# A change to a kernel

A Trainium2 kernel in raw Bass. Each change is traced through the code before it is run; then its result is given, and at the end why.

## The kernel

This version passes the check below. Parts that the changes do not touch are left out, as marked.

~~~python
import concourse.bass as bass
from concourse import mybir
from contextlib import ExitStack, contextmanager
import numpy as np
F32=mybir.dt.float32; F16=mybir.dt.float16; U32=mybir.dt.uint32
ALU=mybir.AluOpType; ACT=mybir.ActivationFunctionType; AX=mybir.AxisListType
NB, NT, KC = 8, 256, 4
DT=0.01; S=1024.0; SW=64.0; US=1.0/(S*SW)
@contextmanager
def cleared(nc, sems):
    yield
    nc.clear_and_free_semaphores(sems)
    nc.all_engine_barrier()
def phase_semaphores(nc, stack):
    own=[]
    stack.enter_context(cleared(nc,own))
    def sem(name):
        own.append(nc.alloc_semaphore(name=name))
        return own[-1]
    return sem
class Chain:
    def __init__(self, eng, sem, base): self.eng, self.sem, self.base, self.n = eng, sem, base, 0
    def did(self, ins):
        self.n += 1; ins.then_inc(self.sem, 1); return self.n
    def after(self, n): self.eng.wait_ge(self.sem, self.base + n)
    def step(self, ins): self.after(self.did(ins))
# ... lines 27 to 29 left out
def consts(nc, K):
    sb=K.sb
    K.ident=sb('ident',[128,128]); K.tri=sb('tri',[128,128]); K.ones=sb('ones',[128,128]); K.iota8=sb('iota8',[128,8])
    s=K.sem('s_consts')
    with nc.Block() as b:
        @b.gpsimd
        def _(e):
            G=nc.gpsimd
            G.memset(K.ident[:],0.0).then_inc(s,1)
            G.memset(K.tri[:],1.0).then_inc(s,1)
            G.memset(K.ones[:],1.0).then_inc(s,1)
            G.iota(K.iota8[:],pattern=[[1,8]],base=0,channel_multiplier=0,allow_small_or_imprecise_dtypes=True).then_inc(s,1)
# ... lines 42 to 48 stand in the diff
        NP=4
        x=side.rearrange('p (i n) -> p i n',n=512); wqk=sb('a_wqk',[128,2,2,64]); wv=sb('a_wv',[128,2,16]); wor=sb('a_wor',[128,16,256]); wos=sb('a_wos',[128,256]); pc=sb('a_pc',[128,4])
        cm=sb('a_cm',[128,4,512]); CB=sb('a_CB',[128,512]); warm=sb('a_warm',[128,8])
        QA=sb('a_QA',[128,2,512]); KA=sb('a_KA',[128,2,512]); QM=sb('a_QM',[128,512]); V4=sb('a_V4',[128,2,4,2,64]); NM=sb('a_NM',[128,4,128])
        PT=sb('a_PT',[128,4,2,512]); CS=sb('a_CS',[128,2,512]); RS=sb('a_RS',[128,2,512]); RV=sb('a_RV',[128,512]); CT=sb('a_CT',[128,2,512])
        ps=[c.enter_context(nc.psum_tensor(f'a_ps{i}',[128,512],F32)) for i in range(8)]
        psE=ps[0:2]; psX=ps[2:4]; psP,psC,psN,psV=ps[4:8]
        s_w=sem('a_w'); s_cm=sem('a_cm'); s_xp=[sem(f'a_x{i}') for i in range(NP)]; s_p=sem('a_p'); s_qk=sem('a_qk'); s_vt=sem('a_vt'); s_v4=sem('a_v4'); s_z=sem('a_z'); s_wos=sem('a_wos'); s_wr=sem('a_wsum'); s_m=sem('a_m')
        s_X=sem('a_X'); s_mx=sem('a_mx'); s_nt=sem('a_nt'); s_qm=sem('a_qm'); s_L=sem('a_L'); s_e=sem('a_e'); s_c=sem('a_c'); s_cs=sem('a_cs'); s_rs=[sem(f'a_rs{i}') for i in range(2)]; s_rc=sem('a_rc'); s_rv=sem('a_rv'); s_ct=sem('a_ct')
        s_o=[sem(f'a_o{i}') for i in range(2)]; s_oc=[sem(f'a_oc{i}') for i in range(2)]
        b_=c.enter_context(nc.Block())
        @b_.sync
        def _(e):
            e.dma_start(x[:,0:4],x_nat[:,0:4]).then_inc(s_xp[0],16)
            for t,d in ((wqk[:],wqk_d),(wv[:],wv_d),(pc[:],pc_d)): e.dma_start(t,d).then_inc(s_w,16)
            for hh in range(2): e.dma_start(cm[hh*64:hh*64+64],cond_row.rearrange('(n h) s -> h n s',h=2)[hh].partition_broadcast(64)).then_inc(s_cm,16)
            for n in range(1,NP): e.dma_start(x[:,4*n:4*n+4],x_nat[:,4*n:4*n+4]).then_inc(s_xp[n],16)
            for o in (0,64): e.dma_start(wor[o:o+16],wo_d).then_inc(s_wos,16)
            e.dma_start(XT[:],xT_d).then_inc(s_res,16)
            for n in range(NP):
                e.wait_ge(s_cs,n+1)
                if n>=2: e.wait_ge(s_rv,n-1)
# ... lines 71 to 76 stand in the diff
        @b_.tensor
        def _(e):
            def proj(n):
# ... lines 80 to 88 left out
            def proj_v(n,kc):
# ... lines 90 to 94 left out
                if kc==3: i.then_inc(s_vt,1)
# ... lines 96 to 121 left out
            def outputs(n):
                e.wait_ge(s_ct,n+1); e.wait_ge(s_e,8*min(n+2,NP)); e.wait_ge(s_mx,8*min(n+3,NP))
                for step in range(4):
                    bank=(psE,psX)[step%2]
                    for hh in range(2):
                        o=hh*64
                        if step>=2: e.wait_ge(s_oc[hh],4*n+step-1)
                        if step<2:
                            for i in range(2):
                                sc=step*2+i
                                j=T.matmul(bank[hh][:,i*256:(i+1)*256],CT[o:o+16,n%2,sc*128:(sc+1)*128],wos[o:o+16,:],start=True,stop=True)
                        else: j=T.matmul(bank[hh][:,:],wos[o:o+16,(step-2)*128:(step-1)*128],CT[o:o+16,n%2,:],start=True,stop=True)
                        j.then_inc(s_o[hh],1)
# ... lines 135 to 137 left out
            for n in range(NP):
                more=n+1<NP
# ... lines 140 to 150 left out
                if more: scan(n+1,2)
                context(n,1)
                scores(n,3)
# ... lines 154 to 161 stand in the diff
            b=2*n+hh; src=((psE,psX)[step%2])[hh]
            if step<2: op(C0T[:,2*step:2*step+2,b*256:(b+1)*256],src[:,:].rearrange('p (h t) -> p h t',h=2)).then_inc(s_oc[hh],1)
            else: op(C0N[:,b*2+step-2,:],src[:,:]).then_inc(s_oc[hh],1)
        @b_.scalar
        def _(e):
            A.activation(warm[:],K.iota8[:],ACT.Exp)
            def evac_v(n):
                e.wait_ge(s_vt,n+1)
                if n>=2: e.wait_ge(s_c,(n-2)*4+4)
                else: e.wait_ge(s_z,3)
                A.activation(V4[:,n%2,:,:,0:16],psV[:,0:128].rearrange('p (k h v) -> p k h v',k=4,h=2),ACT.Copy).then_inc(s_v4,1)
# ... lines 173 to 177 left out
            def evac_c(n):
                e.wait_ge(s_c,n*4+4)
                if n>=2: e.wait_ge(s_ct,n-1); e.wait_ge(s_rs[n%2],n//2*32)
                A.activation(CS[:,n%2,:],psC[:,:],ACT.Copy).then_inc(s_cs,1)
            act=lambda o,i: A.activation(o,i,ACT.Copy)
            evac_v(0)
            for n in range(NP):
                more=n+1<NP
                if n>=1: evac_c(n-1)
# ... lines 187 to 195 stand in the diff
            G.memset(V4[:],1.0).then_inc(s_z,1)
            G.memset(RS[:],1.0).then_inc(s_z,1)
            e.wait_ge(s_wos,32); e.wait_ge(s_z,3)
            for k,j in enumerate((8,4,2,1)):
                for o in (0,64):
                    if k+o>0: e.wait_ge(s_wr,2*k+o//64)
                    dst=wor[o:o+16,0:j,:] if j>1 else wos[o:o+16,:].unsqueeze(1)
                    G.tensor_tensor(dst,wor[o:o+16,0:j,:],wor[o:o+16,j:2*j,:],ALU.add).then_inc(s_wr,1)
            for n in range(NP):
# ... lines 205 to 209 left out
        def _(e):
# ... lines 211 to 230 left out
            def recip(n):
                e.wait_ge(s_rs[n%2],n//2*32+32)
                V.reciprocal(RS[:,n%2,:],RS[:,n%2,:]).then_inc(s_rc,1)
                e.wait_ge(s_rc,n+1)
                if n>=1: e.wait_ge(s_ct,n)
                V.tensor_tensor(RV[:],RS[:,n%2,:],cm[:,n,:],ALU.mult).then_inc(s_rv,1)
            cp=lambda o,i: V.tensor_copy(o,i)
            rows_q(0); rows_k(0)
            for qc in range(4): maximum(0,qc)
            for n in range(NP):
                more=n+1<NP
                if more: rows_q(n+1); rows_k(n+1)
                rows_m(n)
                if more:
                    for qc in range(4):
                        maximum(n+1,qc)
# ... lines 247 to 254 stand in the diff
def route(nc, ch, e, K, L, r, s_d, s_exp):
    V=nc.vector; n=L.shape[1]
    up=lambda a: bc(a[:].unsqueeze(2),[128,n,8])
    io=bc(K.iota8[:].unsqueeze(1),[128,n,8])
    ch.step(V.tensor_reduce(r.mx[:],L,AX.X,ALU.max))
    ch.step(V.tensor_tensor(r.d[:],L,up(r.mx),ALU.subtract))
# ... lines 261 to 263 left out
    ch.step(V.tensor_tensor(r.m[:],r.m[:],io,ALU.add))
    ch.step(V.tensor_reduce(r.idx[:],r.m[:],AX.X,ALU.min))
    ch.step(V.tensor_scalar(r.idx[:],r.idx[:],8.0,None,ALU.add))
    ch.step(V.tensor_tensor(r.oh[:],io,up(r.idx),ALU.is_equal))
    e.wait_ge(s_exp,1)
    ch.step(V.tensor_reduce(r.gate[:],r.ex[:],AX.X,ALU.add))
    ch.step(V.reciprocal(r.gate[:],r.gate[:]))
# ... lines 271 to 282 stand in the diff
        s_w=sem('m_w'); s_wt=[sem(f'm_wt{i}') for i in range(2)]; s_l=sem('m_l'); s_lc=sem('m_lc'); s_lt=sem('m_lt'); s_ch=sem('m_ch'); s_d=sem('m_d'); s_exp=sem('m_exp')
        s_cum=sem('m_cum'); s_idx=sem('m_idx'); s_zero=sem('m_zero'); s_zf=sem('m_zf'); s_sc=sem('m_sc')
        s_up=sem('m_up'); s_silu=sem('m_silu'); s_h=sem('m_h'); s_dn=sem('m_dn'); s_dnc=sem('m_dnc')
        s_xr=sem('m_xr'); s_xt=sem('m_xt'); s_xtc=sem('m_xtc'); s_oe=sem('m_oe'); s_g=[sem(f'm_g{i}') for i in range(16)]; s_gs=sem('m_gs'); s_gt=sem('m_gt'); s_gc=sem('m_gc'); s_ws=[sem(f'm_ws{i}') for i in range(2)]
        V=nc.vector; A=nc.scalar; T=nc.tensor
        NBLK=4
        MS=[128]*5+[64]
        b_=c.enter_context(nc.Block())
# ... lines 291 to 297 stand in the diff
            e.dma_start(xd.rearrange('(r p) n -> p r n',p=128),zero.unsqueeze(1).to_broadcast([128,16,512])).then_inc(s_zf,16)
            def weights(ex,par):
                e.dma_start(w13[par],w13_d[ex]).then_inc(s_ws[par],16)
                e.dma_start(w2[par][:,0:5,:],w2a_d[ex]).then_inc(s_ws[par],16)
                e.dma_start(w2[par][0:64,5,:],w2b_d[ex]).then_inc(s_ws[par],16)
# ... lines 303 to 312 left out
            e.dma_start(wm.rearrange('p (d n) -> p d n',d=4),wih_d).then_inc(s_gw,16)
        @b_.gpsimd
        def _(e):
            e.wait_ge(s_zf,16)
            e.wait_ge(s_idx,2)
            for i in range(16):
                e.indirect_dma_start(xd,IND(sc[:,i:i+1],0),C0N[:,i,:],None,bounds_check=2047,oob_is_err=False).then_inc(s_sc,16)
            e.wait_ge(s_sc,256)
            with looped(e,0,8) as ex:
                e.wait_ge(s_xt, ex)
                e.dma_start(xr[:],xd.rearrange('(r s p) n -> r p s n',p=128,s=2)[ex]).then_inc(s_xr,16)
            e.wait_ge(s_oe,256)
            for i in range(16):
                e.indirect_dma_start(C0N[:,i,:],None,oe,IND(ga[:,i:i+1],0),bounds_check=2047,oob_is_err=False).then_inc(s_g[i],16)
# ... lines 327 to 340 stand in the diff
                    st=m%2; a,bb=ps[st*2],ps[st*2+1]
                    if m<5 and not (isinstance(u0,int) and u0+m<2): e.wait_ge(s_h, u0+m-1)
                    for half,dst in ((0,a),(1,bb)):
                        if m==4 and half==1: e.wait_ge(s_h, u0+4)
# ... lines 345 to 351 stand in the diff
                for dc in range(4):
                    dst=ps[4+dc%2]
                    if dc==0: e.wait_ge(s_dnc, k*4)
                    if dc>=2: e.wait_ge(s_dnc, k*4+dc-1)
                    for m,M in enumerate(MS):
                        i=T.matmul(dst[:,:],w2[1][0:M,m,dc*128:(dc+1)*128],hT[0:M,m,:],start=m==0,stop=m==5)
# ... lines 358 to 361 left out
            T.matmul(ps[6][:,0:128],K.tri[:],oh,start=True,stop=False,skip_group_check=True)
# ... lines 363 to 391 left out
            for g in range(16):
                e.wait_ge(s_gs,g+1)
                if g>=4: e.wait_ge(s_gc,g-3)
                for d in range(4):
                    i=T.transpose(ps[g%4][:,d*128:(d+1)*128],C0N[:,g,d*128:(d+1)*128],K.ident[:])
# ... lines 397 to 405 stand in the diff
                for m,M in enumerate(MS):
                    st=m%2
                    e.wait_ge(s_up,u0+m+1)
                    if not (isinstance(u0,int) and u0+m<2): e.wait_ge(s_h,u0+m-1)
                    A.activation(sA[0:M,st,0:n],ps[st*2][0:M,0:n],ACT.Silu).then_inc(s_silu,1)
# ... lines 411 to 413 left out
            def evac_x():
                A.activation(XdT[:,0:2,:].rearrange('p d n -> p (d n)'),ps[6][:,:],ACT.Copy)
                A.activation(XdT[:,2:4,:].rearrange('p d n -> p (d n)'),ps[7][:,:],ACT.Copy).then_inc(s_xtc,1)
            evac_x()
            def expert(ex,last):
# ... lines 419 to 422 left out
                for s in range(2):
                    e.wait_ge(s_dn,ex*2+16+s+1)
                    e.wait_ge(s_oe,ex*32)
                    A.activation(ob[s],ps[4+s][:,:],ACT.Copy).then_inc(s_dnc,1)
                    e.wait_ge(s_dnc,ex*2+16+s+1)
                    e.dma_start(oe.rearrange('(r s p) n -> r s p n',p=128,s=2)[ex,s],ob[s]).then_inc(s_oe,16)
            with looped(e,0,7) as ex: expert(ex,False)
            expert(7,True)
            for g in range(16):
                e.wait_ge(s_g[g],16)
                A.activation(C0N[:,g,:],C0N[:,g,:],ACT.Copy,scale=gk[:,g:g+1]).then_inc(s_gs,1)
# ... lines 434 to 439 stand in the diff
            route(nc,ch,e,K,ps[7][:,0:128].rearrange('p (i x) -> p i x',x=8),r,s_d,s_exp)
            V.tensor_copy(r.mx[:],r.idx[:]).then_inc(s_idx,1)
            def hs(u0,n):
                for m,M in enumerate(MS):
                    st=m%2
                    e.wait_ge(s_silu,u0+m+1)
                    V.tensor_tensor(hT[0:M,m,0:n],sA[0:M,st,0:n],ps[st*2+1][0:M,0:n],ALU.mult).then_inc(s_h,1)
            def shared(k):
                hs(k*6,512)
                for dc in range(4):
                    e.wait_ge(s_dn,k*4+dc+1)
                    V.tensor_tensor(XT[:,dc,bass.ds(k*512,512)],XT[:,dc,bass.ds(k*512,512)],ps[4+dc%2][:,:],ALU.add).then_inc(s_dnc,1)
# ... lines 452 to 467 left out
            for g in range(16):
                e.wait_ge(s_gt,g+1)
                dst=XT[:,:,g*128:(g+1)*128]
                V.tensor_tensor(dst,dst,ps[g%4][:,:].rearrange('p (d n) -> p d n',d=4),ALU.add).then_inc(s_gc,1)
def gates(nc, K, XT, GRZ, HQ, wih, s_gw, whi, wlo, chi, clo, bhn, whh_d, bih_d, bhh_d, wT_d):
    with ExitStack() as c:
        sb=lambda n,s,d=F32: c.enter_context(nc.sbuf_tensor(n,s,d)); sem=phase_semaphores(nc,c)
        V=nc.vector; A=nc.scalar; T=nc.tensor
        wc=sb('g_wc',[128,4,512]); bgi=sb('g_bgi',[128,12]); bhh=sb('g_bhh',[128,12])
        ps=[c.enter_context(nc.psum_tensor(f'w_ps{i}',[128,512],F32)) for i in range(8)]
        s_w=sem('w_in'); s_wc=sem('w_chunk'); s_gi=sem('w_gi'); s_gc=sem('w_gc'); s_sp=sem('w_split'); s_b=sem('w_bias')
# ... lines 479 to 488 left out
        def _(e):
            e.wait_ge(s_gw,16)
# ... lines 491 to 499 left out
        def _(e):
            e.wait_ge(s_b,2)
            with looped(e,0,4) as k:
                for m in range(12):
                    dst=GRZ[:,m,bass.ds(k*2,2),:] if m<8 else HQ[:,m-8,bass.ds(k*2,2),:]
                    e.wait_ge(s_gi, k*12+m+1)
                    A.activation(dst.rearrange('p b t -> p (b t)'),ps[m%4][:,:],ACT.Identity,bias=bgi[:,m:m+1]).then_inc(s_gc,1)
        @b_.vector
        def _(e):
            e.wait_ge(s_w,32)
            V.tensor_tensor(bgi[:,0:8],bgi[:,0:8],bhh[:,0:8],ALU.add).then_inc(s_b,1)
            V.tensor_copy(m4(bhn[:]),bc(bhh[:,8:12].unsqueeze(2),[128,4,8])).then_inc(s_b,1)
            for i in range(4):
# ... lines 513 to 516 left out
                e.wait_ge(s_sp,i*3+1)
                V.scalar_tensor_tensor(wc[:],wc[:],SW,hi,ALU.mult,ALU.subtract).then_inc(s_sp,1)
                e.wait_ge(s_sp,i*3+2)
# ... lines 520 to 526 stand in the diff
        V=nc.vector; G=nc.gpsimd; A=nc.scalar; T=nc.tensor
        c0=sb('s_c0',[128,32]); warm=sb('s_warm',[128,32])
        hl=sb('g_hl',[128,KC,2,NB],F16); HS=sb('g_HS',[128,2,KC,TL,NB])
        b1=sb('g_b1',[128,32]); hn=sb('g_hn',[128,32]); a1=sb('g_a1',[128,2,32]); ar_=sb('g_ar',[128,32]); az=sb('g_az',[128,32])
        rg=sb('g_r',[128,32]); zg=sb('g_z',[128,32]); tq=sb('g_t',[128,32]); w=sb('g_w',[128,32]); n=sb('g_n',[128,32]); dd=sb('g_d',[128,32]); mm_=sb('g_m',[128,32]); hS=sb('g_hS',[128,32])
        wb=wm[:,0:2048].rearrange('p (d n) -> p d n',d=4); bb=sb('l_bb',[128,4]); ar=wm[:,2048:2592].rearrange('p (d n) -> p d n',d=4); bw=wm[:,2592:3104]
# ... lines 533 to 536 left out
        bi=sb('k_bias',[128,32]); D=sb('k_D',[128,32]); E0=sb('k_E0',[128,32]); G0=sb('k_G0',[128,32]); AQ=sb('k_AQ',[128,2,32]); AP=sb('k_AP',[128,32]); B0=sb('k_B',[128,2,32])
# ... lines 538 to 540 left out
        s_c=sem('in_cond'); s_lw=sem('in_lora'); s_i=sem('init')
        g_hi=sem('g_hi'); g_lo=sem('g_lo'); g_mm=[sem(f'g_mm_{x}') for x in 'rzn']; g_ar=sem('g_ar'); g_az=sem('g_az'); g_sr=sem('g_sr'); g_sz=sem('g_sz'); g_w=sem('g_w'); g_th=sem('g_tanh'); g_hS=sem('g_hS'); g_h=sem('g_h')
        l_h=sem('l_h'); l_ht=sem('l_ht'); l_tr=sem('l_tr'); l_hm=sem('l_hm'); l_o=sem('l_o'); l_x=sem('l_x')
        k_q=sem('k_q'); k_q0=sem('k_q0'); k_hi=sem('k_hi'); k_t=sem('k_tanh'); k_sq=sem('k_sq'); k_lo=sem('k_lo'); k_mm=sem('k_mm'); k_p=sem('k_p'); k_u=sem('k_u'); k_out=sem('k_out'); k_D=sem('k_D'); k_aq=sem('k_aq'); k_ap=sem('k_ap'); s_d=sem('dve')
# ... lines 545 to 551 left out
        hh=h*EPS/6
# ... lines 553 to 564 left out
        def _(e):
# ... lines 566 to 582 left out
            def experts(s):
# ... lines 584 to 586 left out
                if i<2:
                    if i==0:
                        e.wait_ge(g_h,TL*(j+1))
# ... lines 590 to 594 left out
                if 2<=i<10:
                    for u in (2*(i-2),2*(i-2)+1):
                        dc,d=u//4,u%4
                        T.matmul(pso[:,dc*128:(dc+1)*128],wb[:,d,dc*128:(dc+1)*128],hs[:,d,:],start=u==0,stop=False,skip_group_check=True)
                if i==4:
                    e.wait_ge(l_ht,j+1)
                    T.transpose(pst[:,0:128],ht[:],K.ident[:]).then_inc(l_tr,1)
                if i in (10,11):
# ... lines 603 to 605 left out
                    if i==11: x.then_inc(l_o,1)
# ... lines 607 to 616 left out
        def _(e):
# ... lines 618 to 639 left out
            for t in range(NT):
                s=t+LEAD
                for k in range(4):
# ... lines 643 to 648 left out
                    if k==0:
                        A.activation(AQ[:,0,:],q[:,0,:],ACT.Copy,scale=h*a*EPS-1).then_inc(k_aq,1)
                        A.activation(AQ[:,1,:],q[:,0,:],ACT.Copy,scale=cC).then_inc(k_aq,1)
                        e.wait_ge(k_p,t+1)
                        A.activation(AP[:],p[:],ACT.Copy,scale=1-BETA*hh*cG).then_inc(k_ap,1)
# ... lines 654 to 658 left out
        def _(e):
            def drive(t):
                if t%TL==0: e.wait_ge(l_x,4*(t//TL+1))
                if t>0: e.wait_ge(k_u,t)
                G.tensor_tensor(m4(D[:]),XT[:,:,:,t],m4(bi[:]),ALU.add).then_inc(k_D,1)
# ... lines 664 to 675 left out
        def _(e):
# ... lines 677 to 725 left out
            def experts(s,part):
                j,i=s//TL-1,s%TL
                if j<0 or j>=NT//TL: return
                if i==2 and part==0:
                    e.wait_ge(l_h,j+1)
                    at['mx']=ch.did(V.tensor_reduce(mx[:],psh[:,128:136],AX.X,ALU.max))
                elif i==2:
                    ch.after(at['mx'])
                    at['mk']=ch.did(V.scalar_tensor_tensor(mk[:],psh[:,128:136],mx[:,0:1],io[:],ALU.is_ge,ALU.mult))
                elif i==3 and part==0:
                    ch.after(at['mk'])
                    at['ix']=ch.did(V.tensor_reduce(ix[:],mk[:],AX.X,ALU.min))
# ... lines 738 to 746 stand in the diff
            V.tensor_copy(hl[:,:,0,:],m4(c0[:])).then_inc(g_hi,1)
            V.tensor_scalar(bi[:],bi[:],-SHIFT,None,ALU.add).then_inc(s_i,1)
            V.tensor_scalar(io[:],K.iota8[:],-8.0,None,ALU.add).then_inc(s_i,1)
            low(0)
            e.wait_ge(s_i,2)
            V.tensor_copy(io16[:].rearrange('p (x r) -> p x r',r=16),bc(io[:].unsqueeze(2),[128,8,16])).then_inc(s_i,1)
# ... lines 753 to 848 left out
def retrieve_experts(nc, K, XT, HQ, wm, mem, s_pw, rows_d, bup_d, bdn_d, wqr_d, keys_d, de_d, ue_d):
    with ExitStack() as c:
        sb=lambda n,s,d=F32: c.enter_context(nc.sbuf_tensor(n,s,d)); sem=phase_semaphores(nc,c)
        V=nc.vector; A=nc.scalar; T=nc.tensor; G=nc.gpsimd
        NS, NTL = 8, 16
# ... lines 854 to 856 left out
        R=sb('r_mem',[128,4096]); HF=HQ.rearrange('p d n -> p (d n)')
        hT=R[:,0:4096].rearrange('p (k n) -> p k n',k=2); U=wm[:,0:4096].rearrange('p (m n) -> p m n',m=16)
        kbd=R[:,0:1024].rearrange('p (m a n) -> p m a n',a=2,n=64); keys=R[:,1024:1536].rearrange('p (m n) -> p m n',n=64)
        Zs=[x.rearrange('p (t c) -> p t c',c=32) for x in (wm[:,0:4096],mem[:,8192:12288])]
        Ws=[x.rearrange('p (c t) -> p c t',t=128) for x in (wm[:,0:4096],R[:,0:4096])]
        A1=mem[:,12288:14336].rearrange('p (j c) -> p j c',c=32); rB=mem[:,14336:16384].bitcast(F16)
# ... lines 863 to 868 stand in the diff
        CR=sb('p_cr',[128,2,3,64]); r16=sb('p_r16',[128,2,64],F16); PM=sb('p_pm',[128,16,3,64]); z=sb('e_z',[128,64]); zw=sb('e_zw',[128,2,64])
        bank=lambda n: c.enter_context(nc.psum_tensor(n,[128,512],F32))
        psu=[bank('p_up0'),bank('p_up1')]; psd=bank('p_dn'); pss=[[bank(f'p_sim{i}{j}') for j in range(2)] for i in range(2)]; psq=bank('p_pq')
        psz=[psu[0],psu[1],psd]; pst=pss[0]; psw=[psu,pss[1]]; pso=[psd,psq]
        s_w=sem('p_w'); s_kw=sem('p_keys'); s_kb=sem('p_kbd'); s_io=sem('p_iota'); s_m=sem('p_mm'); s_mc=sem('p_mc')
        s_u=sem('p_up'); s_uc=sem('p_uc'); s_h=sem('p_h'); s_hc=sem('p_hc'); s_sim=sem('p_sim'); s_simr=sem('p_simr'); s_d=sem('p_d'); s_ex=sem('p_ex'); s_cr=sem('p_cr'); s_r=sem('p_r'); s_rd=[sem(f'p_rd{i}') for i in range(2)]; s_pq=sem('p_pq'); s_pm=sem('p_pm'); s_ch=sem('p_dve')
        s_de=[sem(f'p_de{i}') for i in range(4)]; s_rb=[sem(f'e_rb{i}') for i in range(2)]; s_bt=sem('e_bt'); s_z=sem('e_dense'); s_zc=sem('e_dense_out'); s_t=sem('e_picked'); s_pr=sem('e_prod'); s_red=sem('e_red'); s_zw=sem('e_zw'); s_wt=sem('e_weight')
        s_ue=[sem(f'e_ue{i}') for i in range(8)]; s_bp=sem('e_bp'); s_aw=sem('e_aw'); s_W=sem('e_spread'); s_wc=sem('e_spread_out'); s_o=sem('e_out'); s_x=sem('e_x')
        b_=c.enter_context(nc.Block())
        @b_.sync
        def _(e):
# ... lines 880 to 886 left out
            def spread(n):
                i,q=n//4,n%4
                if n>=NTL*4: return
                if n>=2: e.wait_ge(s_bt,n-1)
                else: e.wait_ge(s_m,1)
                e.wait_ge(s_rd[i%2],(i//2+1)*16)
                e.dma_start(rB[:,(n%2)*2048:(n%2+1)*2048].rearrange('p (b x) -> p b x',b=2),rows_d[i].rearrange('(b q x) -> q b x',b=2,q=4)[q].partition_broadcast(128)).then_inc(s_rb[n%2],16)
# ... lines 894 to 903 left out
            for x in range(8):
                if x==0: e.wait_ge(s_z,8*NTL)
                if x==4: e.wait_ge(s_t,4*NTL)
                if x==6: e.wait_ge(s_red,NTL)
                e.dma_start(ue[:,x*4:x*4+4,:],ue_d[:,x*4:x*4+4,:]).then_inc(s_ue[x],16)
        @b_.gpsimd
        def _(e):
            G.iota(ior[:],pattern=[[1,128]],base=0,channel_multiplier=0,allow_small_or_imprecise_dtypes=True).then_inc(s_io,1)
            G.iota(iop[:],pattern=[[1,1]],base=0,channel_multiplier=1,allow_small_or_imprecise_dtypes=True).then_inc(s_io,1)
        @b_.tensor
        def _(e):
# ... lines 915 to 958 left out
            def pick(i,q):
# ... lines 960 to 967 left out
                x.then_inc(s_t,1)
            def scatter(i,q):
                if i>=NTL: return
                n=i*4+q
                e.wait_ge(s_aw,i+1); e.wait_ge(s_bp,n+1)
                if n>=2: e.wait_ge(s_wc,2*(n-1))
                else: e.wait_ge(s_simr,NTL)
# ... lines 975 to 981 stand in the diff
                    e.wait_ge(s_wc,8*i+8)
                    if i>=2: e.wait_ge(s_x,i-1)
                    elif i==1: e.wait_ge(s_pm,NTL)
# ... lines 985 to 996 left out
            similar(NTL-2); similar(NTL-1)
            for c4 in range(8): dense(0,c4)
            pairs(NTL-4); pairs(NTL-3)
            for i in range(NTL):
                for q in range(4):
# ... lines 1002 to 1014 stand in the diff
                n=s*8+m//2
                if m%2==0: e.wait_ge(s_u,n+1)
# ... lines 1017 to 1025 left out
            def paired(i):
                e.wait_ge(s_pq,i+1)
                A.activation(PM[:,i].rearrange('p y j -> p (y j)'),psq[:,0:192],ACT.Copy).then_inc(s_pm,1)
            def store(i,c4):
# ... lines 1030 to 1032 left out
                if c4==0 and i>=2: e.wait_ge(s_t,4*i-4)
                A.activation(Zs[i%2][:,:,c4*4:c4*4+4].rearrange('p t c -> p c t'),psz[n%3][:,:].rearrange('p (c t) -> p c t',c=4),ACT.Copy).then_inc(s_zc,1)
            def weight(i):
                e.wait_ge(s_zw,i+1)
                A.activation(PM[:,i,2,:],zw[:,i%2,:],ACT.Silu).then_inc(s_wt,1)
            def spread(i,q):
                n=i*4+q
                e.wait_ge(s_W,n+1)
                if q==0 and i>=2: e.wait_ge(s_o,i-1)
                for b in range(2):
                    A.activation(Ws[i%2][:,:,b*64+q*16:b*64+q*16+16].rearrange('p c j -> p j c'),psw[b][n%2][:,:].rearrange('p (j c) -> p j c',c=32),ACT.Copy).then_inc(s_wc,1)
            e.wait_ge(s_w,32)
            for s in range(NS):
# ... lines 1046 to 1048 left out
                if s==0:
                    e.wait_ge(s_m,1)
                    for n in range(4): A.activation(M[:,n//2,(n%2)*512:(n%2+1)*512],pss[n//2][n%2][:,:],ACT.Copy).then_inc(s_mc,1)
# ... lines 1052 to 1054 left out
            weigh(NTL-3)
            for c4 in range(8): store(0,c4)
            paired(NTL-4); paired(NTL-3)
            for i in range(NTL):
# ... lines 1059 to 1069 stand in the diff
            ch=Chain(e,s_ch,0); at={}
            io=bc(K.iota8[:].unsqueeze(1),[128,64,8])
            pkf=pk[:].rearrange('p h k -> p (h k)')
# ... lines 1073 to 1077 left out
            def top_places(i):
                ch.after(at['s8'])
                at['al']=ch.did(V.tensor_tensor(al.rearrange('p h (a b) -> p h a b',a=8),bc(s8[:,0:8,:].unsqueeze(3),[128,8,8,8]),bc(s8[:,8:16,:].unsqueeze(2),[128,8,8,8]),ALU.add))
# ... lines 1081 to 1083 left out
            def best_pairs(i):
# ... lines 1085 to 1088 left out
                V.tensor_tensor(d[:],sc[:],bc(sc[:,:,0:1],[128,8,8]),ALU.subtract).then_inc(s_d,1)
# ... lines 1090 to 1117 left out
            def shares(i):
# ... lines 1119 to 1121 left out
                V.tensor_tensor(CR[:,i%2,2,:].rearrange('p (h k) -> p h k',h=8),ex[:],bc(sm[:].unsqueeze(2),[128,8,8]),ALU.mult).then_inc(s_cr,1)
            def best(i): best_pairs(i); indices(i); shares(i)
            def rows_hot(n):
# ... lines 1125 to 1127 left out
                if i>=1: e.wait_ge(s_t,n-3)
                else: e.wait_ge(s_u,8*NS)
                V.tensor_scalar(HF[:,q*2048:(q+1)*2048],rB[:,(n%2)*2048:(n%2+1)*2048],iop[:,0:1],None,ALU.is_equal).then_inc(s_bt,1)
            def chunks_hot(i):
                if i>=NTL: return
                e.wait_ge(s_pm,i+1)
                if i==0: e.wait_ge(s_sim,NTL)
                at['A1']=ch.did(V.tensor_tensor(A1,bc(ior[:,0:32].unsqueeze(1),[128,64,32]),bc(PM[:,i,0,:].unsqueeze(2),[128,64,32]),ALU.is_equal))
            def product(n):
                i,q=n//4,n%4
                e.wait_ge(s_t,n+1)
                if q==0: ch.after(at['A1'])
                V.tensor_tensor(A1[:,q*16:(q+1)*16,:],pst[n%2][:,:].rearrange('p (j c) -> p j c',c=32),A1[:,q*16:(q+1)*16,:],ALU.mult).then_inc(s_pr,1)
            def picked(i):
                e.wait_ge(s_pr,4*i+4)
                V.tensor_reduce(z[:],A1,AX.X,ALU.add).then_inc(s_red,1)
                e.wait_ge(s_red,i+1)
                if i>=2: e.wait_ge(s_wt,i-1)
                V.tensor_tensor(zw[:,i%2,:],z[:],PM[:,i,2,:],ALU.mult).then_inc(s_zw,1)
# ... lines 1147 to 1155 stand in the diff
                e.wait_ge(s_wt,i+1)
                ch.step(V.tensor_tensor(AW,bc(ior[:,0:32].unsqueeze(1),[128,64,32]),bc(PM[:,i,0,:].unsqueeze(2),[128,64,32]),ALU.is_equal))
                V.tensor_tensor(AW,AW,bc(PM[:,i,2,:].unsqueeze(2),[128,64,32]),ALU.mult).then_inc(s_aw,1)
            def result(i):
                e.wait_ge(s_o,i+1)
                x=XT[:,:,i*128:(i+1)*128]
                V.tensor_tensor(x,x,pso[i%2][:,:].rearrange('p (d n) -> p d n',d=4),ALU.add).then_inc(s_x,1)
# ... lines 1163 to 1167 left out
            for i in range(NTL-2): top_scores(i); top_places(i); best(i)
            for q in range(4): rows_hot(q)
            top_scores(NTL-2); top_places(NTL-2)
            chunks_hot(0)
            for i in range(NTL):
# ... lines 1173 to 1187 stand in the diff
                pairs_hot(4*i+11)
                result(i)
def attn3(nc, K, XT, CT3, wq_d, wo_d, cond_row, pc_d, rd, ar, br, bw, ar_d, br_d, bw_d, s_fw):
    with ExitStack() as c:
        sb=lambda n,s,d=F32: c.enter_context(nc.sbuf_tensor(n,s,d)); sem=K.sem
        V=nc.vector; A=nc.scalar; T=nc.tensor; G=nc.gpsimd
        NP=32
# ... lines 1195 to 1199 left out
        ps=[c.enter_context(nc.psum_tensor(f't_ps{i}',[128,512],F32)) for i in range(8)]
        psE=ps[0:2]; psX=ps[2:4]; psP,psC,psN,psV=ps[4:8]
        s_w=sem('t_w'); s_c0=sem('t_cm0'); s_cw=sem('t_cm_wo'); s_xt=sem('t_xt'); s_xn=sem('t_xn'); s_m=sem('t_m'); s_p=sem('t_p'); s_qk=sem('t_qk'); s_qs=sem('t_qs'); s_vt=sem('t_vt'); s_v4=sem('t_v4'); s_z=sem('t_z')
        s_X=sem('t_X'); s_mx=sem('t_mx'); s_nt=sem('t_nt'); s_qm=sem('t_qm'); s_L=sem('t_L'); s_e=sem('t_e'); s_c=sem('t_c'); s_cs=sem('t_cs'); s_rs=[sem(f't_rs{i}') for i in range(2)]; s_rc=sem('t_rc'); s_rd=[sem(f't_rd{i}') for i in range(2)]; s_rb=[sem(f't_rb{i}') for i in range(2)]; s_ct=sem('t_ct'); s_o=sem('t_o'); s_oc=sem('t_oc')
        b_=c.enter_context(nc.Block())
        @b_.sync
        def _(e):
            for t,dd in ((wq[:],wq_d),(pc[:],pc_d)): e.dma_start(t,dd).then_inc(s_w,16)
            e.dma_start(cm[:,0:1],cond_row[0:1].partition_broadcast(128)).then_inc(s_c0,16)
            e.dma_start(cm[:,1:8],cond_row[1:8].partition_broadcast(128)).then_inc(s_cw,16)
            e.dma_start(wo[:],wo_d).then_inc(s_cw,16)
# ... lines 1211 to 1223 left out
        def _(e):
# ... lines 1225 to 1243 left out
            def turn_max(n):
                e.wait_ge(s_mx,n*8+8)
                if n>=1: e.wait_ge(s_qm,n)
                e.wait_ge(s_xn,(n+1)//4+1 if n<NP-1 else 8)
                if n>=5: e.wait_ge(s_oc,2*((n-1)//4))
# ... lines 1249 to 1251 left out
            def turn_v(n):
# ... lines 1253 to 1255 left out
                if n>=6: e.wait_ge(s_oc,2*((n-2)//4))
                for kc in range(4):
                    i=T.transpose(psV[:,kc*128:(kc+1)*128],qs[:,kc*128:(kc+1)*128],K.ident[:])
                i.then_inc(s_vt,1)
# ... lines 1260 to 1307 left out
        def _(e):
# ... lines 1309 to 1328 left out
            def evac_c(n):
                e.wait_ge(s_c,n*4+4)
                if n>=2: e.wait_ge(s_ct,n-1)
                if n>=2: e.wait_ge(s_rs[n%2],n//2*32)
                A.activation(CS[:,n%2,:],psC[:,:],ACT.Copy).then_inc(s_cs,1)
# ... lines 1334 to 1359 left out
        def _(e):
# ... lines 1361 to 1381 left out
            def recip(n):
                e.wait_ge(s_rs[n%2],n//2*32+32)
                V.reciprocal(RC[:,n%2,:],RC[:,n%2,:]).then_inc(s_rc,1)
# ... lines 1385 to 1399 left out
def lora3(nc, K, XT, HT, ar, br, bw, s_w, out, s_x):
    with ExitStack() as c:
        sb=lambda n,s,d=F32: c.enter_context(nc.sbuf_tensor(n,s,d)); sem=K.sem
        V=nc.vector; A=nc.scalar; T=nc.tensor
        lg=sb('f_lg',[128,2,512]); r=route_bufs(sb,'f',16); og=sb('f_og',[128,16,8]); ohT=sb('f_ohT',[8,2048]); ex8=sb('f_ex8',[8,512]); mk=sb('f_mk',[128,4,512]); hm=sb('f_hm',[128,2,4,512])
        ps=[c.enter_context(nc.psum_tensor(f'f_ps{i}',[128,512],F32)) for i in range(8)]
        psH=ps[0:4]; psT=ps[4]; psM=ps[4:6]; psL=ps[6:8]; psO=ps[6:8]
        s_l=sem('f_l'); s_lc=sem('f_lc'); s_lt=sem('f_lt'); s_ch=sem('f_ch'); s_d=sem('f_d'); s_exp=sem('f_exp'); s_oh=sem('f_oh'); s_ot=sem('f_ot'); s_otc=sem('f_otc'); s_e8=sem('f_e8')
# ... lines 1408 to 1420 left out
        def _(e):
            def logits(g):
# ... lines 1423 to 1425 left out
                i.then_inc(s_l,1)
# ... lines 1427 to 1434 left out
            def outputs(k,dc):
                if dc==0: e.wait_ge(s_hm,4*k+4)
                if 4*k+dc>=2: e.wait_ge(s_oc,4*k+dc-1)
                for m in range(4):
                    i=T.matmul(psO[dc%2][:,:],bw[:,m,dc*128:(dc+1)*128],hm[:,k%2,m,:],start=m==0,stop=m==3)
                i.then_inc(s_o,1)
# ... lines 1441 to 1443 left out
            e.wait_ge(s_lc,4)
# ... lines 1445 to 1463 left out
        def _(e):
            e.wait_ge(s_w,64); e.wait_ge(s_e8,2)
            for g in range(2):
                e.wait_ge(s_l,g+1)
                for o in (0,64): A.activation(lg[o:o+8,g,:],psL[g][o:o+8,:],ACT.Identity,bias=br[o:o+8,0:1]).then_inc(s_lc,1)
            e.wait_ge(s_ch,2)
            A.activation(r.ex[:],r.d[:],ACT.Exp).then_inc(s_exp,1)
            for k in range(4):
                e.wait_ge(s_ot,k+1)
                A.activation(ohT[:,cols(k)],ps[4+k][0:8,:],ACT.Copy,scale=1.0/64).then_inc(s_otc,1)
            for k in range(4):
                for m in range(4):
                    e.wait_ge(s_m,k*4+m+1)
                    if k>=1: e.wait_ge(s_hm,4*k-4+m+1)
                    A.activation(mk[:,m,:],psM[m%2][:,:],ACT.Copy).then_inc(s_mk,1)
        @b_.vector
        def _(e):
            V.memset(lg[0:72],0.0).then_inc(s_e8,1)
            V.tensor_copy(ex8[:].rearrange('p (x r) -> p x r',r=64),bc(K.ident[0:8,0:8].unsqueeze(2),[8,8,64])).then_inc(s_e8,1)
# ... lines 1483 to 1485 left out
            V.tensor_tensor(og[:],r.oh[:],bc(r.gate[:].unsqueeze(2),[128,16,8]),ALU.mult).then_inc(s_oh,1)
# ... lines 1487 to 1492 left out
            def result(k):
                for dc in range(4):
                    e.wait_ge(s_o,k*4+dc+1)
                    V.tensor_tensor(XT[:,dc,cols(k)],psO[dc%2][:,:],XT[:,dc,cols(k)],ALU.add).then_inc(s_oc,1)
# ... lines 1497 to 1500 left out
def decoder_layers(nc, x_nat, xT, cond, cond32, wqk0, wv0, pc0, wo0, wg, w13, w2a, w2b, sw13, sw2a, sw2b,
                   wih, whh, bih, bhh, wb, bb, ar1, bw1, couplingT, bias32, wup, bup, wdn, bdn, wq, keys, deT, ue,
                   wq3, wo3, pc, ar3, br3, bw3, out):
    with ExitStack() as c:
        K=NS()
        K.sb=lambda n,s,d=F32: c.enter_context(nc.sbuf_tensor(n,s,d))
        K.sem=lambda n: c.enter_context(nc.semaphore(n))
        consts(nc,K)
        XT=K.sb('XT',[128,4,2048]); s_x=K.sem('s_x')
        xd=nc.dram_tensor('expert_rows',[2048,512],F32,kind='Internal').ap()
        rows=nc.dram_tensor('expert_places',[16,8192],F16,kind='Internal').ap()
        rd=nc.dram_tensor('sum_rows',[2,64,16],F32,kind='Internal').ap()
        oe=nc.dram_tensor('expert_out',[2048,512],F32,kind='Internal').ap()
        with ExitStack() as c1:
            HQ=c1.enter_context(nc.sbuf_tensor('HQ',[128,4,8,256],F32))
            v4=lambda a: a[:].rearrange('p d (b t) -> p d b t',b=NB)
            with ExitStack() as c2:
# ... lines 1518 to 1526 stand in the diff
                    sb=lambda n,s,d=F32: c3.enter_context(nc.sbuf_tensor(n,s,d))
                    whi=sb('g_whi',[128,4,1536],F16); wlo=sb('g_wlo',[128,4,1536],F16); chi=sb('k_whi',[128,4,512],F16); clo=sb('k_wlo',[128,4,512],F16); bhn=sb('g_bhn',[128,32])
                    gates(nc,K,XT,GRZ,HQ,wm[:].rearrange('p (d n) -> p d n',d=4),s_gw,whi,wlo,chi,clo,bhn,whh,bih,bhh,couplingT)
                    scan(nc,K,v4(XT),GRZ,HQ,wm[:],whi,wlo,chi,clo,bhn,cond32,bias32,wb,bb,ar1,bw1,wup_s,wdn_s,wup,wdn,s_pw)
                QT=HQ[:].rearrange('p d b t -> p d (b t)')
                retrieve_experts(nc,K,XT,QT,wm[:],flat,s_pw,rows,bup,bdn,wq,keys,deT,ue)
            ar=c1.enter_context(nc.sbuf_tensor('f_ar',[128,4,520],F32)); br=c1.enter_context(nc.sbuf_tensor('f_br',[128,1],F32)); bw=c1.enter_context(nc.sbuf_tensor('f_bw',[128,4,512],F32)); s_fw=K.sem('f_w')
            attn3(nc,K,XT,QT,wq3,wo3,cond,pc,rd,ar[:],br[:],bw[:],ar3,br3,bw3,s_fw)
            lora3(nc,K,XT,QT,ar,br,bw,s_fw,out,s_x)
def kernel(x, cond_2048, **w):
# ... lines 1537 to 1542 left out
    wqk0=np.zeros((256,2,64),np.float32); pc0=np.zeros((128,4),np.float32)
# ... lines 1544 to 1555 left out
    ins=dict(
        x_nat=x.reshape(8,2,128,512).transpose(2,0,1,3).reshape(128,16,512),
        xT=x.transpose(2,0,1).reshape(4,128,2048).transpose(1,0,2),
        cond=cond, cond32=cond.T.reshape(4,128,8).transpose(1,0,2).reshape(128,32),
        wqk0=rows(wqk0.reshape(256,128)).reshape(128,2,2,64), wv0=rows(w['L0_cond_Wv'][1]), pc0=pc0, wo0=w['L0_cond_Wo'].reshape(16,16,256).transpose(1,0,2),
        wg=rows(w['L0_ffn_Wg']),
        w13=np.concatenate([w['L0_ffn_W1'],w['L0_ffn_W3']],2).reshape(8,4,128,1408).transpose(0,2,1,3),
        w2a=w2[:,:640].reshape(8,5,128,512).transpose(0,2,1,3), w2b=w2[:,640:],
        sw13=rows(np.concatenate([w['L0_ffn_sw1'],w['L0_ffn_sw3']],1)), sw2a=rows(sw2[:640]), sw2b=sw2[640:],
        wih=rows(w['L1_cond_W_ih']), whh=rows(w['L1_cond_W_hh']), bih=vec(w['L1_cond_b_ih']), bhh=vec(w['L1_cond_b_hh']),
# ... lines 1566 to 1587 left out
~~~

## The check

Each version is built for the chip and then run in the instruction-level simulator with its race detector on. The run must end, and the outputs must be finite and agree with the reference within bounds. A version can fail by a data race, a semaphore race, a deadlock, NaN or inf, wrong values, a read of memory that it has not written, or a refusal by the build. The simulator fills memory that was never written with NaN and refuses most reads of bytes that still belong to an earlier tile.

## Change 1, to the kernel above

~~~diff
--- before.py
+++ after.py
@@ -42,7 +42,7 @@
             e.wait_ge(s,4)
             G.affine_select(out=K.ident[:],in_=K.ident[:],compare_op=ALU.not_equal,fill=1.0,base=0,pattern=[[-1,128]],channel_multiplier=1)
             G.affine_select(out=K.tri[:],in_=K.tri[:],compare_op=ALU.is_ge,fill=0.0,base=0,pattern=[[1,128]],channel_multiplier=-1)
-def attn0(nc, K, XT, s_res, C0T, C0N, side, xT_d, x_nat, wqk_d, wv_d, wo_d, cond_row, pc_d):
+def attn0(nc, K, XT, s_res, C0T, C0N, side, xT_d, x_nat, wqk_d, wv_d, wo_d, cond_row, pc_d, sw13_d, s_sw):
     with ExitStack() as c:
         sb=lambda n,s,d=F32: c.enter_context(nc.sbuf_tensor(n,s,d)); sem=phase_semaphores(nc,c)
         V=nc.vector; A=nc.scalar; T=nc.tensor; G=nc.gpsimd
@@ -71,6 +71,9 @@
                 else: e.wait_ge(s_z,3)
                 e.dma_start(RS[0:32,n%2],CS[32:64,n%2]).then_inc(s_rs[n%2],16)
                 e.dma_start(RS[64:96,n%2],CS[96:128,n%2]).then_inc(s_rs[n%2],16)
+                if n==2:
+                    e.wait_ge(s_vt,NP)
+                    e.dma_start(side[:,0:8*H].rearrange('p (d n) -> p d n',d=4),sw13_d).then_inc(s_sw,16)
         def evicted(e,n):
             if n>0:
                 for hh in range(2): e.wait_ge(s_oc[hh],n)
@@ -154,8 +157,9 @@
                 if more: scan(n+1,3)
                 context(n,2)
                 if n==0: e.wait_ge(s_wr,8)
-                if n>=1: outputs(n-1)
+                if 1<=n<NP-1: outputs(n-1)
             context(NP-1,3)
+            outputs(NP-2)
             outputs(NP-1)
         def copy_out(e,op,n,hh,step):
             e.wait_ge(s_o[hh],4*n+step+1)
@@ -187,9 +191,9 @@
                 exps(n,0)
                 if more: evac_v(n+1)
                 for kc in range(1,4): exps(n,kc)
+                if n==NP-1: evac_c(n)
                 if n>=1:
                     for step in range(4): copy_out(e,act,n-1,0,step)
-            evac_c(NP-1)
             for step in range(4): copy_out(e,act,NP-1,0,step)
         @b_.gpsimd
         def _(e):
@@ -247,8 +251,9 @@
                         if qc==1 and n>=1: recip(n-1)
                 elif n>=1: recip(n-1)
                 if n>=1:
-                    for step in range(4): copy_out(e,cp,n-1,1,step)
-            recip(NP-1)
+                    for step in range(4):
+                        copy_out(e,cp,n-1,1,step)
+                        if n==NP-1 and step==1: recip(n)
             for step in range(4): copy_out(e,cp,NP-1,1,step)
 H=704
 def bc(ap,shape): return ap.to_broadcast(shape)
@@ -271,12 +276,12 @@
 def route_bufs(sb,t,n):
     r=NS(); r.mx=sb(t+'_mx',[128,n]); r.d=sb(t+'_d',[128,n,8]); r.m=sb(t+'_m',[128,n,8]); r.idx=sb(t+'_idx',[128,n]); r.oh=sb(t+'_oh',[128,n,8]); r.ex=sb(t+'_ex',[128,n,8]); r.gate=sb(t+'_gate',[128,n])
     return r
-def moe0(nc, K, XT, s_res, C0T, C0N, side, wm, s_gw, wih_d, wg_d, w13_d, w2a_d, w2b_d, sw13_d, sw2a_d, sw2b_d, xd, oe):
+def moe0(nc, K, XT, s_res, C0T, C0N, side, wm, s_gw, wih_d, wg_d, w13_d, w2a_d, w2b_d, s_sw, sw2a_d, sw2b_d, xd, oe):
     CAP=256
     with ExitStack() as c:
         sb=lambda n,s,d=F32: c.enter_context(nc.sbuf_tensor(n,s,d)); sem=K.sem
         wg=sb('m_wg',[128,4,8]); w13=[wm[:,0:8*H].rearrange('p (d n) -> p d n',d=4),side[:,0:8*H].rearrange('p (d n) -> p d n',d=4)]; w2=[sb(f'm_w2{i}',[128,6,512]) for i in range(2)]
-        lg=sb('m_lg',[8,2048]); r=route_bufs(sb,'m',16)
+        lg=sb('m_lg',[128,2,512]); r=route_bufs(sb,'m',16)
         pos=sb('m_pos',[128,16,8]); ps1=sb('m_place',[128,16]); keep=sb('m_keep',[128,16]); gk=sb('m_gk',[128,16]); fl=sb('m_fl',[128,16]); sc=sb('m_sc',[128,16],U32); ga=sb('m_ga',[128,16],U32)
         zero=wm[:,8*H:8*H+512]; xr=sb('m_xr',[128,2,512]); XdT=side[:,5632:6656].rearrange('p (d n) -> p d n',d=4); sA=side[:,6656:7680].rearrange('p (s n) -> p s n',s=2); hT=sb('m_hT',[128,6,512]); ob=[side[:,7680:8192],sb('m_ob1',[128,512])[:]]
         ps=[c.enter_context(nc.psum_tensor(f'm_ps{i}',[128,512],F32)) for i in range(8)]
@@ -291,7 +296,6 @@
         @b_.sync
         def _(e):
             e.dma_start(wg[:],wg_d).then_inc(s_w,16)
-            e.dma_start(w13[1],sw13_d).then_inc(s_wt[1],16)
             e.dma_start(w2[1][:,0:5,:],sw2a_d).then_inc(s_wt[1],16)
             e.dma_start(w2[1][0:64,5,:],sw2b_d).then_inc(s_wt[1],16)
             e.wait_ge(s_zero,1)
@@ -327,14 +331,15 @@
         @b_.tensor
         def _(e):
             e.wait_ge(s_w,16)
-            for k in range(4):
-                if k>=1: e.wait_ge(s_lc,k)
+            for g in range(2):
                 for d in range(4):
-                    i=T.matmul(ps[6][0:8,:],wg[:,d,:],C0T[:,d,k*512:(k+1)*512],start=d==0,stop=d==3)
+                    for x in range(2):
+                        i=T.matmul(ps[6-2*g][x*64:x*64+8,:],wg[:,d,:],C0T[:,d,(2*g+x)*512:(2*g+x+1)*512],start=d==0,stop=d==3)
                 i.then_inc(s_l,1)
             e.wait_ge(s_lc,4)
-            for i in range(16):
-                j=T.matmul(ps[7][:,i*8:i*8+8],lg[:,i*128:(i+1)*128],K.ident[0:8,0:8],start=True,stop=True)
+            for g in range(2):
+                for i in range(4):
+                    j=T.matmul(ps[7][:,0:128].rearrange('p (k i x) -> p k i x',k=4,i=4)[:,2*g:2*g+2,i,:],lg[0:72,g,i*128:(i+1)*128],K.ident[0:72,:].rearrange('p (x c) -> p x c',x=2)[:,:,0:8],start=True,stop=True)
             j.then_inc(s_lt,1)
             def up(x,par,u0,n):
                 for m,M in enumerate(MS):
@@ -345,7 +350,7 @@
                         for d in range(4):
                             i=T.matmul(dst[0:M,0:n],w13[par][:,d,half*H+m*128:half*H+m*128+M],x(d),start=d==0,stop=d==3)
                     i.then_inc(s_up,1)
-            e.wait_ge(s_wt[1],48)
+            e.wait_ge(s_sw,16); e.wait_ge(s_wt[1],32)
             def shared(k):
                 up(lambda d:C0T[:,d,bass.ds(k*512,512)],1,k*6,512)
                 e.wait_ge(s_h, k*6+6)
@@ -397,9 +402,10 @@
                 i.then_inc(s_gt,1)
         @b_.scalar
         def _(e):
-            for k in range(4):
-                e.wait_ge(s_l,k+1)
-                A.activation(lg[:,k*512:(k+1)*512],ps[6][0:8,:],ACT.Copy).then_inc(s_lc,1)
+            e.wait_ge(s_zero,2)
+            for g in range(2):
+                e.wait_ge(s_l,g+1)
+                for o in (0,64): A.activation(lg[o:o+8,g,:],ps[6-2*g][o:o+8,:],ACT.Copy).then_inc(s_lc,1)
             e.wait_ge(s_ch,2)
             A.activation(r.ex[:],r.d[:],ACT.Exp).then_inc(s_exp,1)
             def silu(u0,n):
@@ -434,6 +440,7 @@
         @b_.vector
         def _(e):
             V.memset(zero,0.0).then_inc(s_zero,1)
+            V.memset(lg[0:72],0.0).then_inc(s_zero,1)
             ch=Chain(e,s_ch,0)
             e.wait_ge(s_res,16)
             e.wait_ge(s_lt,1)
@@ -520,7 +527,7 @@
                 V.tensor_scalar(lo,wc[:],S,None,ALU.mult).then_inc(s_sp,1)
 EPS, ALPHA, BETA = 0.08, 0.7, 0.8
 SHIFT=ALPHA/BETA
-LEAD, TL = 32, 16
+LEAD, TL = 29, 16
 def scan(nc, K, XT, GRZ, HQ, wm, whi, wlo, chi, clo, bhn, cond_d, bias_d, wb_d, bb_d, ar_d, bw_d, wup, wdn, wup_d, wdn_d, s_pw):
     with ExitStack() as c:
         sb=lambda n,s,d=F32: c.enter_context(nc.sbuf_tensor(n,s,d)); sem=phase_semaphores(nc,c)
@@ -738,9 +745,9 @@
                 elif i==3:
                     ch.after(at['ix'])
                     V.scalar_tensor_tensor(ht[:],io16[:],ix[:,0:1],psh[:,0:128],ALU.is_equal,ALU.mult).then_inc(l_ht,1)
-                elif i in (12,13):
-                    dc=2*(i-12)+part
-                    e.wait_ge(l_o,j+1)
+                elif i==12:
+                  e.wait_ge(l_o,j+1)
+                  for dc in (2*part,2*part+1):
                     x=XT[:,dc,:,j*TL:(j+1)*TL].rearrange('p b t -> p t b')
                     V.scalar_tensor_tensor(x,pso[:,dc*128:(dc+1)*128].rearrange('p (t b) -> p t b',b=NB),bb[:,dc:dc+1],x,ALU.add,ALU.add).then_inc(l_x,1)
             e.wait_ge(s_c,32)
@@ -863,6 +870,7 @@
         BT=HF.rearrange('p (q b j s) -> p q b j s',q=4,b=2,j=16); Bp=HF.rearrange('p (q j r) -> p q j r',q=4,j=16)
         sel=sb('p_sel',[128,2048]); al=sel[:,0:512].rearrange('p (h x) -> p h x',h=8); eq=sel[:,512:1536].rearrange('p (s n i) -> p s n i',s=2,i=8)
         AW=sel[:].rearrange('p (j c) -> p j c',c=32)
+        B0=[x.rearrange('p (j r) -> p j r',r=128) for x in (wm[:,4096:6144],R[:,0:2048],R[:,2048:4096],HF[:,0:2048])]
         bup=sb('p_bup',[128,16]); bdn=sb('p_bdn',[128,2]); ior=sb('p_ior',[128,128]); iop=sb('p_iop',[128,1])
         s8=sb('p_s8',[128,16,8]); i8=sb('p_i8',[128,16,8],U32); i8f=sb('p_i8f',[128,16,8]); sc=sb('p_sc',[128,8,8]); pk=sb('p_pk',[128,8,8],U32); ab=sb('p_ab',[128,2,64],U32); abf=sb('p_abf',[128,2,64])
         xy=sb('p_xy',[128,2,64]); ix=sb('p_ix',[128,64]); ixs=sb('p_ixs',[128,64],U32); cru=sb('p_cru',[128,2,64],U32); d=sb('p_d',[128,8,8]); ex=sb('p_ex',[128,8,8]); sm=sb('p_sm',[128,8])
@@ -975,7 +983,8 @@
                 for j in range(16):
                     for b in range(2):
                         for h in range(2):
-                            x=T.matmul(psw[b][n%2][h*64:(h+1)*64,j*32:(j+1)*32],Bp[b*64:(b+1)*64,q,j,h*64:(h+1)*64],AW[b*64:(b+1)*64,q*16+j,:],start=True,stop=True)
+                            hot=B0[q] if i==0 else Bp[:,q]
+                            x=T.matmul(psw[b][n%2][h*64:(h+1)*64,j*32:(j+1)*32],hot[b*64:(b+1)*64,j,h*64:(h+1)*64],AW[b*64:(b+1)*64,q*16+j,:],start=True,stop=True)
                 x.then_inc(s_W,1)
             def combine(i,q):
                 if q==0:
@@ -1002,13 +1011,15 @@
                     dense(i+1,2*q)
                     pick(i,q)
                     dense(i+1,2*q+1)
+                    if i==NTL-1: scatter(0,q)
                 if i==1: pairs(NTL-2)
                 if i==3: pairs(NTL-1)
-            for q in range(4): scatter(0,q)
             for i in range(NTL):
                 for q in range(4):
-                    scatter(i+1,q)
+                    if i>=1: scatter(i+1,q)
+                    elif q==3: scatter(1,2); scatter(1,3)
                     combine(i,q)
+                    if i==0 and q<2: scatter(1,q)
         @b_.scalar
         def _(e):
             def hidden(s,m):
@@ -1059,11 +1070,12 @@
                 for q in range(4):
                     store(i+1,2*q); store(i+1,2*q+1)
                     if q==1 and i>=1: weight(i-1)
+                    if i==NTL-1: spread(0,q)
                 if i==0: weigh(NTL-2)
                 if i==1: paired(NTL-2); weigh(NTL-1)
                 if i==3: paired(NTL-1)
             weight(NTL-1)
-            for i in range(NTL):
+            for i in range(1,NTL):
                 for q in range(4): spread(i,q)
         @b_.vector
         def _(e):
@@ -1147,9 +1159,11 @@
             def pairs_hot(n):
                 if n>=4*NTL: return
                 i,q=n//4,n%4
-                if i>=1: e.wait_ge(s_W,n-3)
-                else: e.wait_ge(s_t,4*NTL-3+q)
-                V.tensor_tensor(Bp[:,q],bc(ior[:].unsqueeze(1),[128,16,128]),bc(PM[:,i,1,q*16:(q+1)*16].unsqueeze(2),[128,16,128]),ALU.is_equal).then_inc(s_bp,1)
+                if i==0 and q>=1: e.wait_ge(s_t,4*NTL-3)
+                if i==1: e.wait_ge(s_t,4*NTL)
+                if i==1 and q==0: e.wait_ge(s_W,4)
+                if i>=2: e.wait_ge(s_W,n-3)
+                V.tensor_tensor(B0[q] if i==0 else Bp[:,q],bc(ior[:].unsqueeze(1),[128,16,128]),bc(PM[:,i,1,q*16:(q+1)*16].unsqueeze(2),[128,16,128]),ALU.is_equal).then_inc(s_bp,1)
             def weights_hot(i):
                 if i>=NTL: return
                 if i>=1: e.wait_ge(s_W,4*i)
@@ -1173,15 +1187,16 @@
                 for q in range(4):
                     product(4*i+q)
                     rows_hot(4*i+4+q)
+                    if i==NTL-1 and q<3: pairs_hot(q+1)
                 if i==0: best(NTL-2)
                 picked(i)
                 chunks_hot(i+1)
                 if i==1: top_scores(NTL-1); top_places(NTL-1); best(NTL-1)
-            for q in range(4): pairs_hot(q)
-            weights_hot(0)
-            for q in range(3): pairs_hot(4+q)
+                if i==NTL-4: weights_hot(0)
+                if i==NTL-3: pairs_hot(0)
+            for q in range(1,4): pairs_hot(4+q)
+            pairs_hot(4)
             weights_hot(1)
-            pairs_hot(7)
             for i in range(NTL):
                 for q in range(3): pairs_hot(4*i+8+q)
                 weights_hot(i+2)
@@ -1518,9 +1533,10 @@
                 GRZ=c2.enter_context(nc.sbuf_tensor('GRZ',[128,8,8,256],F32))
                 flat=GRZ[:].rearrange('p m b t -> p (m b t)')
                 C0T=HQ[:].rearrange('p d b t -> p d (b t)'); C0N=flat[:,0:8192].rearrange('p (i n) -> p i n',n=512); side=flat[:,8192:16384]
-                attn0(nc,K,XT,s_x,C0T,C0N,side,xT,x_nat,wqk0,wv0,wo0,cond,pc0)
+                s_sw=K.sem('m_sw13')
+                attn0(nc,K,XT,s_x,C0T,C0N,side,xT,x_nat,wqk0,wv0,wo0,cond,pc0,sw13,s_sw)
                 wm=c2.enter_context(nc.sbuf_tensor('wm',[128,6144],F32)); s_gw=K.sem('s_gw')
-                moe0(nc,K,XT,s_x,C0T,C0N,side,wm[:],s_gw,wih,wg,w13,w2a,w2b,sw13,sw2a,sw2b,xd,oe)
+                moe0(nc,K,XT,s_x,C0T,C0N,side,wm[:],s_gw,wih,wg,w13,w2a,w2b,s_sw,sw2a,sw2b,xd,oe)
                 wup_s=flat[:,0:8192].rearrange('p (d n) -> p d n',d=4); wdn_s=flat[:,8192:12288].rearrange('p (c n) -> p c n',c=16)
                 s_pw=c2.enter_context(nc.semaphore('p_weights'))
                 with ExitStack() as c3:
~~~

### Trace

1. Hunks in order.
- `attn0` signature gains `sw13_d, s_sw`. The sync queue at `n==2` waits `s_vt>=4`, then loads `side[:,0:5632]`.
- PE: `outputs(2)` moves behind `context(3,3)`.
- ACT: `evac_c(3)` moves ahead of the copies of n=2, hh=0.
- DVE: `recip(3)` moves between steps 1 and 2 of the n=2, hh=1 copies.
- `moe0`: `lg` becomes [128,2,512]; logits go to ps[6] and ps[4]; `s_wt[1]` 48 becomes 32 plus `s_sw`; `s_zero` gains a second increment.
- `scan`: LEAD 32 becomes 29; all `l_x` work is done at i==12.
- `retrieve_experts`: `B0` list; pass 0 of `scatter`, `spread` and `pairs_hot` moves into the previous loop.
- Caller: `s_sw` is created and passed.

2. Early load into `side`. Does it overwrite `x` while PE reads it? `x` is `side`, and `proj_v(3)` increments `s_vt` at kc==3. TensorE matmuls complete in program order, so `s_vt>=4` covers earlier PE readers. `H` is global and set before the call; 8*704=5632=4*1408, the shape of `w13[1]`. `s_sw` comes from `K.sem`, so the phase clear does not touch it. `evac_c(2)`, which feeds `s_cs>=3`, does not need this DMA. Closed by `e.wait_ge(s_vt,NP)`.

3. Deadlock at the attention tail? PE: `context(3,3)`, then `outputs(2)`. ACT at n=3: `evac_c(2)`, exps, `evac_c(3)` with `s_c>=16`, now reached before any `outputs(2)`; then the copies. DVE: `recip(2)`, copies of steps 0 and 1, then `recip(3)`, which needs `s_rs[1]>=64`. Those DMAs need `s_cs>=4`, already given by ACT, and `s_rv>=2`. `outputs(2)` steps 0 and 1 need only `s_ct>=3`, `s_e>=32` and `s_mx>=32`. No cycle in the printed waits.

4. Do the `outputs` banks stay protected? `bank=(psE,psX)[step%2]`: steps 0 and 2 use psE, steps 1 and 3 use psX. The only eviction wait inside is `if step>=2: e.wait_ge(s_oc[hh],4*n+step-1)`.
- For n=2, step 2 waits 9 and step 3 waits 10, so copies of steps 0 and 1 are finished.
- `outputs(2)` step 2 then fills psE[hh], and the copy that reads it raises `s_oc[hh]` to 11. Step 3 fills psX[hh], whose copy raises it to 12.
- `outputs(3)` step 0 writes psE[hh] with no `s_oc` wait. It needs 11. Step 1 writes psX[hh] and needs 12. Only step 2 waits, for 13.

5. What ordered this before the change? `outputs(3)` opens with `s_ct>=4`. That context product needs `RV` from `recip(3)`, hence the row sums from `evac_c(3)`. In the old order ACT ran all four n=2 copies for hh=0 before `evac_c(NP-1)`, and DVE ran all four for hh=1 before `recip(NP-1)`. So `s_ct>=4` stood in for `s_oc>=12` on both halves.

6. Does that still hold? ACT now has `if n==NP-1: evac_c(n)` before `copy_out(e,act,n-1,0,step)`; `s_cs=4` says nothing of any hh=0 copy. DVE runs `if n==NP-1 and step==1: recip(n)`, so `s_rv=4` covers hh=1 steps 0 and 1 only. The copies of steps 2 and 3 sit after it.

7. Could another wait cover it? `s_e>=32` comes from exps, before those copies. `s_mx>=32` comes from maxima, also earlier. PE's own queue supplies nothing about readers on ACT or DVE. For middle trips, `outputs(0)` and `outputs(1)` are separated by scans and scores of another row; here `outputs(NP-2)` and `outputs(NP-1)` are adjacent. Helper `evicted` waits on `s_oc`, but neither printed call is preceded by it. The gpsimd body that makes `s_ct` is left out; reusing `CT[:,1]` at n=3 needs only `outputs(1)` finished, count 8, which does not cover 11. On the printed lines, the PE write of psE[hh] is unordered with the ACT or DVE read of the same bank. The Trainium skill's PSUM page says the hardware does not arbitrate such a pair and that guards must be by bank and quadrant. A timeline where the copies happen to finish first would not supply an order.

8. `moe0` logits. Two groups interleave in one bank: outputs at partitions 0–7 and 64–71. Does one start flag clear the other's bits? The PSUM page puts the zero region at bank by written quadrant; quadrants 0 and 2 are disjoint. For the turn, K is 72 and rows 8–63 must be finite: `V.memset(lg[0:72],0.0)` with `e.wait_ge(s_zero,2)` precedes ACT's writes, and PE waits `s_lc>=4`. The identity view takes columns 0–7 and 64–71; output block (2g+x)*4+i matches the token order. ps[4] is reused only after that wait.

9. Weight counts. Two DMAs remain on `s_wt[1]`, 32, and `s_sw>=16` covers the third. Closed.

10. `scan`. Expert block j finishes at s=16(j+1)+12, t=16j-1, and `drive(16j)` needs `l_x>=4(j+1)`. Each part does two dc, four increments in total. The loop placement is left out; nothing printed contradicts it.

11. Retrieval. `B0[3]` is HF[0:2048], last read by `pick(15,0)`; `s_t>=61` covers it. `pairs_hot(4)` rewrites it after `s_W>=4`. The order 5,6,7,4 would let `s_bp>=5` pass before Bp[:,0] exists, but `scatter(1,0)` also waits `s_aw>=2`, raised by `weights_hot(1)` behind `pairs_hot(4)`. `spread(1,0)` writes R only after `s_W>=5`, past the pass-0 readers of B0[1] and B0[2]. AW aliases `al`/`eq`, whose last use is at i==1, ahead of `weights_hot(0)` at i==12. Other users of wm[:,4096:6144] are partly left out.

12. Ranking. The first fault met is in the first phase: `outputs(3)` steps 0 and 1 overwrite psE and psX with no order against the n=2 copies of steps 2 and 3. The remaining places close or rest on hidden lines. The forecast is a data race in PSUM; the residual doubt is a stronger wait in the omitted gpsimd lines.

Verdict before the run: it fails with a data race (chance of passing: 14 in 100).

### Result

The version failed with a data race.

~~~text
PsumBankConflict: PSUM bank conflict (core 0): PE WRITE(a_ps0) and the earlier Activation READ(a_ps0) both use PSUM bank 0, partitions 0-31, and nothing orders them: the earlier instruction is Activation instruction #52 and engine PE is only synchronized with Activation instructions through #51.
Prior Instruction I-649 : ACT Activation wait:S[a_o0]>=11 out=[dt.float32@GRZ_set+4096:[[16384, 128], [1, 512]]] in=[dt.float32@a_ps0_set:[[512, 128], [1, 512]], 0, 1, 0] func=ActivationFunctionType.Copy  update:S[a_oc0]++1
Current Instruction I-497 :  PE Matmult wait:S[a_mx]>=32 out=[dt.float32@a_ps0_set:[[512, 128], [1, 256]]] in=[dt.float32@a_wos_set:[[256, 16], [1, 256]], dt.float32@a_CT_set+512:[[1024, 16], [1, 128]]] start_tensor_calc=True stop_tensor_calc=True tile_size=(32, 128) tile_position=(0, 0) 
~~~

## Trying a fix

Steps 4 to 6 found this fault. `I-497` is `outputs(3)` step 0 for `hh=0`; its latest printed wait is `S[a_mx]>=32`. `I-649` is the ACT copy of n=2, step 2, which waits `S[a_o0]>=11` and reads `a_ps0`. PE lacks `s_oc[0]>=11`.

~~~diff
--- before.py
+++ after.py
@@ -129,5 +129,5 @@
                     for hh in range(2):
                         o=hh*64
-                        if step>=2: e.wait_ge(s_oc[hh],4*n+step-1)
+                        if step>=2 or n==NP-1: e.wait_ge(s_oc[hh],4*n+step-1)
                         if step<2:
                             for i in range(2):
~~~

For n=3 the formula gives 11 before psE and 12 before psX, per half, so both ACT and DVE readers are covered. Both copy streams can reach 12 without `outputs(3)`: `evac_c(3)` and `recip(3)` need only earlier PE work, so no cycle appears. Every `s_oc` increment of one half comes from one engine in order. Residual risk lies in later phases, where early pair tables or the shorter `LEAD` may meet left-out users. Chance of passing: 80 in 100.

The patched version passed the check.

The run confirms that the guard clears the report under the check; the patched version was not run on a chip. It cures the fault: 11 and 12 are the counts the two banks need. Step 0 may still run beside the n=2 copy of step 3. The forecast's "need only earlier PE work" is false: `recip(3)` also waits `s_rs[1]>=64`, raised by DMAs, and `s_ct>=3`. Neither depends on `outputs(3)`, so its conclusion that no cycle appears holds.

## Why change 1 failed

A PE write into a PSUM bank must be ordered after the ACT or DVE copy that reads the same bank and quadrant, by that copy's count or by another wait that implies it. The Trainium skill's PSUM page says that an overlap on one bank and quadrant is not arbitrated.

Before the change `s_ct>=4` stood for all four n=2 copies of each half, because those copies preceded `evac_c(NP-1)` on ACT and `recip(NP-1)` on DVE. The change puts `evac_c(3)` ahead of all four copies on ACT and `recip(3)` ahead of those of steps 2 and 3 on DVE, so `s_ct>=4` no longer covers the copies of steps 2 and 3. The message names only the pair on `a_ps0`; that the other three banks are exposed follows from the printed lines.

A chip is exposed too: an overlap raises `PSUM_COLLISION` and can give readers wrong data.

The trace in hindsight. The forecast was right, by the true cause. Steps 4 to 7 decided it.

The last sentence of step 4 is false: in `outputs(3)` step 3 also waits, for 14. Steps 0 and 1 are the ones without a wait, so the finding stands. One phrase of step 6 is too wide: `s_cs=4` says nothing of "any hh=0 copy". ACT's hh=0 copies of n=0 and n=1 stand before `evac_c(3)` in its queue, so of the copies issued for earlier rows it leaves out those of n=2.

Step 7 left the gpsimd body that makes `s_ct` open; the message settles that it adds no order for this pair. Steps 3, 10 and 11 rest partly on left-out lines. The patched version differs from the failing one in the guard alone, so its pass settles their doubts for the simulator: the attention tail ends, and the `scan` and retrieval changes stand.

To carry over. When an evacuation that feeds a semaphore is moved ahead of other copies on the same engine, list the PSUM banks whose reuse relied on that semaphore standing for those copies, and check that the next writer waits on the copies' own count or on another wait that still implies it.
